# A change to a kernel

A Trainium2 kernel in raw Bass. Each change is traced through the code before it is run; then its result is given, and at the end why.

## The inputs

The reference program's inputs, by name, type and shape:

~~~text
x: float32 [8, 512, 512]
ctx_1024: float32 [8, 120, 512]
g_xattn: float32 [1]
g_ffn: float32 [1]
L0_xattn_Wq: float32 [512, 512]
L0_xattn_bq: float32 [512]
L0_xattn_Wk: float32 [512, 512]
L0_xattn_bk: float32 [512]
L0_xattn_Wv: float32 [512, 512]
L0_xattn_bv: float32 [512]
L0_xattn_We: float32 [8, 512, 512]
L0_xattn_be: float32 [8, 512]
L0_xattn_Wo: float32 [512, 512]
L0_xattn_bo: float32 [512]
L0_ffn_w_gate: float32 [512, 8]
L0_ffn_w_expert: float32 [512, 512]
L0_ffn_b_expert: float32 [512]
~~~

## The kernel

This version passes the check below. Parts that the changes do not touch are left out, as marked.

~~~python
from contextlib import ExitStack
import concourse.bass as bass
from concourse import mybir
F32 = mybir.dt.float32
F32R = mybir.dt.float32r
F16 = mybir.dt.float16
BF16 = mybir.dt.bfloat16
U32 = mybir.dt.uint32
ALU = mybir.AluOpType
ACT = mybir.ActivationFunctionType
AX = mybir.AxisListType
P = 128
B, S, D = 8, 512, 512
SK = 120
H, DK = 16, 32
NE = 8
CAP = 100
NT = S // P
NK = D // P
HJ = P // DK
HALF = B // 2
SH = S // 2
QK_SCALE = 16.0
V_SCALE = 16.0
ATTN_SCALE = 4.0
RDEN_SCALE = 64.0
MIX_SCALE = 64.0
FFN_SCALE = 64.0
GATE_SCALE = 64.0
# ... lines 30 to 35 stand in the diff
STACK = 3 * DK + 1
NW = 8
CT = (B * SK + P - 1) // P
WARM_FIRST, WARM_UNITS = 6, 7
TABLE_SCALE = 64.0
ACT_STACKS = ((2, 0), (2, 1))
STACK_DMAS = 3 * HJ - len(ACT_STACKS)
FAR = 1.0e6
def build(nc, x, ctx, g_xattn, g_ffn, Wq, bq, Wk, bk, Wv, bv, We, be, Wo, bo, w_gate, w_expert, b_expert, out):
    assert x.shape == (B, S, D) and ctx.shape == (B, SK, D) and H * DK == D
# ... lines 46 to 50 left out
    k_scratch = nc.dram_tensor("k_scratch", (B, 3 * DK, HJ, NK * SK), F16, kind="Internal").ap()
    with ExitStack() as st:
        def sb(name, shape, dt):
            return st.enter_context(nc.sbuf_tensor(name, shape, dt))
        def sem(name):
            return st.enter_context(nc.semaphore(name))
        xb = sb("xb", [P, NX, NT, D], F32)
        wqT_hi = sb("wqT_hi", [P, NK, D], F16)
        wqT_lo = sb("wqT_lo", [P, NK, D], F16)
        mixT_hi = sb("mixT_hi", [P, NK, D], F16)
        mixT_lo = sb("mixT_lo", [P, NK, D], F16)
        with nc.sbuf_tensor("wkT_hi", [P, NK, D], F16) as wkT_hi, nc.sbuf_tensor("wkT_lo", [P, NK, D], F16) as wkT_lo:
            pass
        v_all = sb("v_all", [SK, B, D], F32)
        k_hi = sb("k_hi", [P, B, NK, SK], F16)
        mix_bias = sb("mix_bias", [P, D], F32)
        ident = sb("ident", [P, P], F32)
        tri = sb("tri", [P, P], BF16)
        ones_bf = sb("ones_bf", [P, P], BF16)
# ... lines 70 to 75 stand in the diff
        wg_over = sb("wg_over", [P, NE], F32)
        bv_bc = sb("bv_bc", [SK, D], F32)
        ctx_last = sb("ctx_last", [P, 2, NK, SK], F16)
        wgc = sb("wgc", [P, NK, DK], F32)
        wog = sb("wog", [P, NK, DK], F32)
        cb_col = sb("cb_col", [P, 1], F32)
        route_hi = sb("route_hi", [P, 2, NK, DK], F16)
        route_both = sb("route_both", [P, 2, NK, DK], F16)
        part_x = sb("part_x", [P, 2, S], F32)
        partT = sb("partT", [P, S], F32)
# ... lines 86 to 91 left out
        tanh_g = sb("tanh_g", [P, 2], F32)
        mix_scale = sb("mix_scale", [P, 1], F32)
        gate_scale = sb("gate_scale", [P, 1], F32)
        be_col = sb("be_col", [P, NK], F32)
        be_hi = sb("be_hi", [P, NK], F16)
# ... lines 97 to 102 stand in the diff
        rank8 = sb("rank8", [P, NT, NE], F32)
        table = sb("table", [CAP, NW, NE], F32)
        b_bc = sb("b_bc", [P, D], F32)
        base_cnt = sb("base_cnt", [P, 2, NT, NE], BF16)
        bn_raw = sb("bn_raw", [P, 2, NT, 6], F32)
# ... lines 108 to 112 left out
        with ExitStack() as pro:
# ... lines 114 to 117 left out
            woT_hi = pb("woT_hi", [P, NK, D], F16)
            woT_lo = pb("woT_lo", [P, NK, D], F16)
            sum_hi = pb("sum_hi", [P, NK, D], F16)
            sum_lo = pb("sum_lo", [P, NK, D], F16)
            be_sb = pb("be_sb", [NE, D], F32)
            bo_bc = pb("bo_bc", [P, D], F32)
# ... lines 124 to 126 left out
        attn_hi = sb("attn_hi", [P, NK, S], F16)
        attn_lo = sb("attn_lo", [P, NK, S], F16)
        rden = sb("rden", [P, SH], F32)
        rden_hi = sb("rden_hi", [P, SH], F16)
        rden_both = sb("rden_both", [P, SH], F16)
        xn_hi = sb("xn_hi", [P, NK, NT, P], F16)
        xn_lo = sb("xn_lo", [P, NK, NT, P], F16)
        with ExitStack() as pro:
            ctx_raw = pb("ctx_raw", [P, CT, D], F32)
            ctxT_hi = pb("ctxT_hi", [P, NK, B * SK], F16)
            ctxT_lo = pb("ctxT_lo", [P, NK, B * SK], F16)
            k_lo = pb("k_lo", [P, B, NK, SK], F16)
        xn = sb("xn", [P, NT, D], F32)
        xnT_hi = sb("xnT_hi", [P, NK, S], F16)
        xnT_lo = sb("xnT_lo", [P, NK, S], F16)
        k_stack = sb("k_stack", [P, 2, HJ, NK * SK], F16)
        q_hi = sb("q_hi", [P, NK, S], F16)
        q_lo = sb("q_lo", [P, NK, S], F16)
        q_stack = sb("q_stack", [P, HJ, NK, S], F16)
        neg_max = sb("neg_max", [P, NT, HJ, NK], F32)
        shift = sb("shift", [H, S], F16)
# ... lines 148 to 158 left out
        place_hot = sb("place_hot", [P, NT, CAP], F16)
        word = sb("word", [P, NT, NW], F16)
        entry = sb("entry", [P, NT, NW, NE], F16)
# ... lines 162 to 178 left out
        ps = st.enter_context(nc.psum_tensor("ps", [P, 8, 512], F32))
        quad = ps[:, 0:4, :]
        num_b, den_b, g0_b, g1_b = (ps[:, i, :] for i in range(4, 8))
        pair_b = (g1_b, g0_b)
        s_const = sem("s_const")
# ... lines 184 to 189 stand in the diff
        s_tanh = sem("s_tanh")
        s_wt = {n: [sem(f"s_{n}{i}") for i in range(NK)] for n in ("wkT", "wvT", "wqT", "woT")}
        s_raw = [sem(f"s_raw{i}") for i in range(5)]
        s_ctx = [sem(f"s_ctx{i}") for i in range(CT)]
        s_pt = sem("s_pt")
# ... lines 195 to 242 left out
        s_x2t = [[sem(f"s_x2t{part}{pair}") for part in ("h", "l")] for pair in range(2)]
        s_rowt = [[sem(f"s_rowt{part}{pair}") for part in ("h", "l")] for pair in range(2)]
# ... lines 245 to 281 left out
        s_to = sem("s_to")
        s_sca = sem("s_sca")
        s_x2h = sem("s_x2h")
        s_x2l = sem("s_x2l")
        s_lm = sem("s_lm")
# ... lines 287 to 294 stand in the diff
            n_dve = sum(u["dve"] is not None for u in units) + (dve is not None)
            done = ([(s_pa, n_act)] if act else []) + ([(s_pv, n_dve)] if dve else [])
            i = len(units)
            if late:
                bank = (4, 7, 6, 4, 7, 6)[i - late[0]]
                before = next(u["done"] for u in reversed(units) if u["bank_no"] == bank)
            else:
                bank, before = i % 8, units[i - 8]["done"] if i >= 8 else []
            units.append(dict(pe=pe, needs=list(needs), free=before, bank=ps[:, bank, :], bank_no=bank,
                              act=act, dve=dve, done=done))
            made[name] = done
        def needs_of(*names):
            return [w for n in names for w in made[n]]
        def copy_evac(i, dst, view):
            if i % 2 == 0:
                return dict(act=lambda e, b: e.activation(dst, view(b), ACT.Copy))
            return dict(dve=lambda e, b: e.tensor_copy(dst, view(b)))
        def pair_evac(hi, lo, view, scale):
            return dict(act=lambda e, b: e.activation(hi, view(b), ACT.Copy, scale=scale),
                        dve=lambda e, b: e.scalar_tensor_tensor(out=lo, in0=view(b), scalar=scale,
                                                                in1=hi, op0=ALU.mult, op1=ALU.subtract))
        def turn(src_of, n, cols, rows):
            def pe(e, b):
                for i in range(n):
                    ins = e.transpose(b[0:rows, i * cols:(i + 1) * cols], src_of(i), ident[0:cols, 0:cols])
                return ins
            return pe
        consts = [(s_set, 3)]
        slots = [r_[:, :, :] for r_ in raw] + [xb[:, 2, :, :], xb[:, 3, :, :]]
        slot_of = {"wkT": 0, "wvT": 1, "wqT": 2, "woT": 3, "we0": 4,
# ... lines 325 to 332 left out
        def ctx_unit(t):
            n = ctx_tile(t).stop - t * P
            unit(("ctxT", t), turn(lambda i: ctx_raw[0:n, t, i * P:(i + 1) * P], NK, n, P),
                 consts + [(s_ctx[t], 16)],
                 **pair_evac(ctxT_hi[:, :, ctx_tile(t)], ctxT_lo[:, :, ctx_tile(t)],
                             lambda b: b[:, 0:NK * n].rearrange("p (k s) -> p k s", k=NK), 1.0))
        def weight_units(name, whole=None, pair=None, scale=1.0):
            for i in range(NK):
# ... lines 341 to 343 left out
                if pair is None:
                    evac = copy_evac(i, whole[:, :, cols], view)
                else:
                    evac = pair_evac(pair[0][:, :, cols], pair[1][:, :, cols], view, scale)
                unit((name, i), pe, consts + [(s_wt[name][i], 16)], **evac)
# ... lines 349 to 358 left out
        def k_units(half, between=()):
            lo_b, hi_b = half * HALF, (half + 1) * HALF
            for g in range(NK):
                def pe(e, b, g=g):
                    return products3(e, b[:, 0:HALF * SK],
                                     lambda p, k: (wkT_hi, wkT_lo)[p][:, k, g * P:(g + 1) * P],
                                     lambda p, k: (ctxT_hi, ctxT_lo)[p][:, k, lo_b * SK:hi_b * SK],
                                     [made[n][1] for n in ctx_tiles(lo_b, hi_b)] if (half, g) == (0, 0) else None)
                needs = needs_of(*[("wkT", k) for k in range(NK)], *ctx_tiles(lo_b, hi_b), "bias")
                if (half, g) == (0, 0):
                    needs = needs_of(*[("wkT", k) for k in range(NK)], "bias") + [made[n][0] for n in ctx_tiles(lo_b, hi_b)]
                unit(("k", half, g), pe, needs,
                     act=lambda e, b, g=g: e.activation(
                         k_hi[:, lo_b:hi_b, g, :], b[:, 0:HALF * SK].rearrange("p (b s) -> p b s", s=SK),
                         ACT.Identity, bias=bias_cols[:, NK + g:NK + g + 1]),
                     dve=lambda e, b, g=g: e.scalar_tensor_tensor(
                         out=k_lo[:, lo_b:hi_b, g, :], in0=b[:, 0:HALF * SK].rearrange("p (b s) -> p b s", s=SK),
                         scalar=bias_cols[:, NK + g:NK + g + 1], in1=k_hi[:, lo_b:hi_b, g, :],
                         op0=ALU.add, op1=ALU.subtract))
                if g < len(between):
                    between[g]()
        def v_unit(b_):
# ... lines 381 to 384 left out
            def pe(e, b):
                return products3(e, b[0:SK, :], rows_of, lambda p, k: (mixT_hi, mixT_lo)[p][:, k, :])
            unit(("v", b_), pe,
                 needs_of(*[("wvT", k) for k in range(NK)], *ctx_tiles(b_, b_ + 1)) + [(s_const, 16 * N_CONST)]
                 + ([(s_last, 2)] if b_ == B - 1 else []),
                 dve=lambda e, b: e.scalar_tensor_tensor(out=v_all[:, b_, :], in0=b[0:SK, :], scalar=1.0 / V_SCALE,
                                                          in1=bv_bc[:, :], op0=ALU.mult, op1=ALU.add))
# ... lines 392 to 410 stand in the diff
        def gates_unit():
            def pe(e, b):
# ... lines 413 to 427 stand in the diff
                    ins = e.matmul(b[n * DK:(n + 1) * DK, :], wgc[:, n, :], slots[slot_of["woT"]][:, n, :],
# ... lines 429 to 445 stand in the diff
                    e.matmul(b[0:2 * NE, 0:1], wog[:, o, 0:2 * NE], be_col[:, o:o + 1], start=(o == 0), stop=False)
                for n in range(NK):
                    ins = e.matmul(b[0:2 * NE, 0:1], wgc[:, n, 0:2 * NE], bias_cols[:, 2 * NK + n:2 * NK + n + 1],
                                   start=False, stop=(n == NK - 1))
                return ins
            unit("cb", pe, needs_of("wog", "be_col", "bias"),
                 dve=lambda e, b: e.tensor_copy(cb_col[0:2 * NE, :], b[0:2 * NE, 0:1]))
        def bias_part_unit():
            def pe(e, b):
                for n, (i, w) in enumerate(((be_hi, woT_hi), (be_hi, woT_lo), (be_lo, woT_hi))):
                    for o in range(NK):
                        ins = e.matmul(b[o * DK:(o + 1) * DK, :], i[:, o:o + 1].to_broadcast([P, DK]), w[:, o, :],
# ... lines 458 to 470 stand in the diff
                steps = [(o, i, j) for o in range(NK) for i, j in ((0, 0), (0, 1), (1, 0))]
                for n, (o, i, j) in enumerate(steps):
                    ins = e.matmul(b[:, :], left(i, o), right[j][:, o, :], start=(n == 0), stop=(n == len(steps) - 1))
                return ins
            wo = (woT_hi, woT_lo)
            for k in range(NK):
                def pe(e, b, k=k):
                    return three(e, b, lambda i, o: (sum_hi, sum_lo)[i][:, o, k * P:(k + 1) * P], wo)
                unit(("mix", k), pe, needs_of(*[("woT", o) for o in range(NK)]) + [(s_sumh, 1), (s_suml, k + 1)]
                     + ([(s_qhi, 3 + k), (s_qlo, 3 + k)] if k < 2 else []),
                     act=lambda e, b, k=k: e.activation(mixT_hi[:, k, :], b, ACT.Copy, scale=mix_scale[:, 0:1]),
                     dve=lambda e, b, k=k: e.scalar_tensor_tensor(
                         out=mixT_lo[:, k, :], in0=b, scalar=mix_scale[:, 0:1], in1=mixT_hi[:, k, :],
                         op0=ALU.mult, op1=ALU.subtract))
        def gate_units():
            def pe(e, b):
                for o in range(NK):
                    ins = e.matmul(b[o * DK:(o + 1) * DK, :], wog[:, o, :], w_sum[:, o, :], start=True, stop=True)
                return ins
            unit("gateT", pe, needs_of("wog", "mix_bias") + [(s_ws, NE - 1)],
                 act=lambda e, b: e.activation(partT[:, :], b[:, :], ACT.Copy, scale=gate_scale[:, 0:1]))
        def x_unit(t):
            cols = slice(t * P, (t + 1) * P)
            unit(("x", t), turn(lambda k: xn[:, t, k * P:(k + 1) * P], NK, P, P), consts + [(s_xn, t + 1)],
                 **pair_evac(xnT_hi[:, :, cols], xnT_lo[:, :, cols], lambda b: b.rearrange("p (k s) -> p k s", k=NK), 1.0))
        weight_units("wkT", pair=(wkT_hi, wkT_lo), scale=QK_SCALE)
        unit("bias", turn(lambda i: bias_rows[:, :], 1, 3 * NK, P), consts + [(s_bqk, 16 * 3)],
             dve=lambda e, b: e.tensor_tensor(bias_cols[:, :], b[:, 0:3 * NK], bias_unit[:, :], ALU.mult))
        for t in range(HALF + 1):
            ctx_unit(t)
        k_units(0, [lambda t=t: ctx_unit(t) for t in range(HALF + 1, CT)])
        weight_units("wvT", pair=(mixT_hi, mixT_lo), scale=V_SCALE)
# ... lines 503 to 509 stand in the diff
        gate_out_rows_unit()
        for b_ in range(1, B - 1):
            v_unit(b_)
            if b_ == 3:
# ... lines 514 to 522 left out
        N_FIRST = len(units)
        FIRST_ACT = sum(u["act"] is not None for u in units)
        FIRST_DVE = sum(u["dve"] is not None for u in units)
        Q_BANK_DONE = next(u["done"] for u in reversed(units) if u["bank_no"] == 7)
# ... lines 527 to 530 left out
        N_LATE = len(units) - N_FIRST
        N_ACT = sum(u["act"] is not None for u in units)
        N_DVE = sum(u["dve"] is not None for u in units)
        last_turn = {n: 1 + max(i for i, u in enumerate(units) if u["done"] == made[(n, NK - 1)])
                     for n in ("wkT", "wvT", "wqT", "woT")}
        last_turn["woT"] = 1 + max(i for i, u in enumerate(units) if u["done"] == made["wogT"])
        CTX_TURNED = 1 + max(i for i, u in enumerate(units) if u["done"] == made[("ctxT", CT - 1)])
        last_k = {h: made[("k", h, NK - 1)] for h in range(2)}
# ... lines 539 to 579 left out
        def _(e):
            def load(dst, src, s):
                e.dma_start(dst, src).then_inc(s, 16)
            def w_view(w):
                return w.rearrange("(t p) d -> p t d", p=P)
            def load_tiles(n, w):
                for i in range(NK):
                    load(slots[slot_of[n]][:, i, :], w[i * P:(i + 1) * P, :], s_wt[n][i])
# ... lines 588 to 596 stand in the diff
            load(bv_bc[:, :], bv.partition_broadcast(SK), s_const)
            load_tiles("woT", Wo)
            load(xb[:, 0, :, :], x_rows[0], s_x[0])
            for ex in range(NE):
                name, slot = f"we{ex}", slot_of[f"we{ex}"]
# ... lines 602 to 609 left out
                load(slots[slot], w_view(We[ex]), s_raw[slot])
                if ex == 2:
                    load(xb[:, 1, :, :], x_rows[1], s_x[1])
                    load(bo_bc[:, :], bo.partition_broadcast(P), s_bo)
                    load(b_bc[:, :], b_expert.partition_broadcast(P), s_bex)
            e.wait_ge(s_pt, last_turn["woT"])
            load(xb[:, 2, :, :], x_rows[2], s_x[2])
# ... lines 617 to 623 left out
            def store_tiles(b, tiles):
                for t in tiles:
                    e.wait_ge(s_x1, 4 * b + t + 1)
                    load(out_rows[b][:, t, :], xb[:, b % NX, t, :], s_st)
            def turn_pairs(dst, src, ready, s_):
                for pair in range(2):
                    for part in range(2):
                        e.wait_ge(ready[part][0], ready[part][1] + 2 * pair + 2)
                        e.dma_start(dst[part][:, 8 * pair:8 * (pair + 1), :],
                                    src[part].rearrange("p x c -> p (x c)")[:, 8 * P * pair:8 * P * (pair + 1)],
                                    transpose=True).then_inc(s_[pair][part], 16)
            first_units_over(e)
            for r in range(-1, B):
                if ok(r + 1):
                    slot = (r + 1) % 2
                    e.wait_ge(s_sc, 4 * max(0, r))
                    load(k_stack[0:3 * DK, slot, :, :], k_scratch[r + 1], s_ks[slot])
# ... lines 641 to 681 left out
        def _(e):
# ... lines 683 to 697 left out
            e.wait_ge(s_set, 1)
# ... lines 699 to 704 left out
            e.wait_ge(s_set, SET)
# ... lines 706 to 713 left out
            def scores(b, g):
                if g == 0:
                    e.wait_ge(s_setv, SETV - 2)
                    e.wait_ge(s_set, SET + 2)
# ... lines 718 to 743 left out
            def value_sums(b, g):
# ... lines 745 to 748 left out
                for j in range(HJ):
                    row = slice(j * DK, (j + 1) * DK)
                    col = g * P + j * DK
# ... lines 752 to 756 left out
            def gate_mix(b, _):
                if b == 0:
# ... lines 759 to 761 left out
                    fold(e, g0_b).then_inc(s_mg, 1)
# ... lines 763 to 790 left out
            def q_steps(b, g, steps_of):
                col = slice(g * P, (g + 1) * P)
# ... lines 793 to 999 left out
        def _(e):
            def act(out_, in_, func=ACT.Copy, **kw):
                return e.activation(out_, in_, func, **kw)
            for i, b_ in enumerate((bq, bk, bo)):
                e.dma_start(bias_rows[i * NK:(i + 1) * NK, :], b_.rearrange("(t p) -> t p", p=P)).then_inc(s_bqk, 16)
            def store_k(half):
                for s_, n in last_k[half]:
                    e.wait_ge(s_, n)
                for part, src in enumerate((k_hi, k_hi, k_lo)):
                    for j in range(HJ):
                        bs = slice(half * HALF, (half + 1) * HALF)
                        e.dma_start(k_scratch[bs, part * DK:(part + 1) * DK, j, :].rearrange("b d s -> d b s"),
                                    src[j * DK:(j + 1) * DK, bs, :, :].rearrange("d b g s -> d b (g s)")
                                    ).then_inc(s_kst, 16)
            def prepare(_, i):
                u = units[i]
                if u["act"] is not None:
# ... lines 1017 to 1022 left out
            def first_rows():
                e.wait_ge(*made["gates"][0])
                act(mix_scale[:, :], tanh_g[:, 0:1], scale=MIX_SCALE / (NE * SUM_SCALE * OUT_SCALE)).then_inc(s_tanh, 1)
                act(gate_scale[:, :], tanh_g[:, 0:1], scale=MIX_SCALE / NE).then_inc(s_tanh, 1)
                e.wait_ge(s_tanh, 2)
                e.wait_ge(s_pt, CTX_TURNED)
                e.wait_ge(s_x0s, 2)
# ... lines 1030 to 1036 stand in the diff
                prepare(0, i)
                if i >= 4 and units[i - 4]["done"] == made[("k", 0, NK - 1)]:
                    store_k(0)
            first_units_over(e)
            def sum_high(_, __):
                e.wait_ge(s_ws, NE - 1)
                act(sum_hi[:, :, :], w_sum[:, :, :], scale=SUM_SCALE).then_inc(s_sumh, 1)
            def rden_high(b, _):
                e.wait_ge(s_rec, b + 1)
                e.wait_ge(s_bc, 4 * b)
                act(rden_hi[:, :], rden[:, :], scale=hi_sign[:, 0:1]).then_inc(s_rhi, 1)
            def shift_row(b, _):
                e.wait_ge(s_mt, b + 1)
                e.wait_ge(s_rsh, 16 * b)
                act(shift[:, :], den_b[0:H, :], scale=1.0 / SHIFT_UNIT).then_inc(s_sh, 1)
                if b == B - 1:
                    e.wait_ge(s_sh, B)
                    e.wait_ge(s_sc, 4 * b)
                    e.dma_start(q_stack[3 * DK:STACK, :, :, :].rearrange("o j g s -> o (j g) s"),
# ... lines 1056 to 1061 left out
            def exp(b, g):
# ... lines 1063 to 1066 left out
                act(probs[:, g % 2, :, :], quad[0:SK, :, :], ACT.Exp,
                    scale=1.0 / (QK_SCALE * QK_SCALE * float(DK) ** 0.5)).then_inc(s_ex, 1)
# ... lines 1069 to 1073 left out
            def stack_q(b, i):
                part, j = ACT_STACKS[i]
                e.wait_ge(s_qhi, 4 * b + 4)
                e.wait_ge(s_sc, 4 * b)
                act(q_stack[part * DK:(part + 1) * DK, j, :, :],
                    q_hi[j * DK:(j + 1) * DK, :, :]).then_inc(s_rsk, 1)
            def value_out(b, g):
# ... lines 1081 to 1083 left out
                act(attn[:, g, :], value_bank(b, g), scale=1.0 / RDEN_SCALE).then_inc(s_num, 1)
            def route_x_out(b, _):
                e.wait_ge(s_px, b + 1)
                e.wait_ge(s_pte, max(0, b - 1))
                act(part_x[:, b % 2, :], route_bank(b)).then_inc(s_pxe, 1)
# ... lines 1089 to 1091 left out
            def expert_high(b, _):
                if b == B - 1:
                    e.wait_ge(s_we, 16)
                    e.wait_ge(s_q, 4 * B)
                    act(wqT_hi[:, :, :], xb[:, B % NX, :, :], scale=FFN_SCALE).then_inc(s_wehi, 1)
            def gate_mix_high(b, _):
                if b == 0:
                    e.wait_ge(s_mg, 1)
                    for part in (route_hi, route_both):
                        act(part[:, 1, :, NE:2 * NE],
                            g0_b[:, 0:NK * NE].rearrange("p (k e) -> p k e", k=NK),
                            scale=ATTN_SCALE * MIX_SCALE).then_inc(s_mgh, 1)
# ... lines 1104 to 1159 left out
        def _(e):
            e.memset(wgc[:, :, :], 0.0).then_inc(s_setv, 1)
            e.memset(den_sel[:, :], 0.0).then_inc(s_setv, 1)
            e.wait_ge(s_setv, 2)
            for h in range(2):
                first = h * (NK * DK + DK // 2)
                e.memset(den_sel[:, first:first + NK * (DK + 1)].rearrange("p (g c) -> p g c", g=NK)[:, :, 0:DK // 2:NK],
                         1.0 / (ATTN_SCALE * RDEN_SCALE)).then_inc(s_setv, 1)
            e.wait_ge(s_set, 3)
            for h in range(2):
                row_of = ident[:, :].rearrange("p (j h c g) -> p h c g j", h=2, c=NK, g=NK)
                e.tensor_tensor(head_sel[:, h, :, :].rearrange("p g (j d) -> p g j d", d=DK),
                                row_of[:, h, 0, :, :].unsqueeze(3).to_broadcast([P, NK, HJ, DK]),
                                row_of[:, h, 1, :, :].unsqueeze(3).to_broadcast([P, NK, HJ, DK]),
                                ALU.add).then_inc(s_setv, 1)
            e.tensor_reduce(low_row[:, :], ident[:, :].rearrange("p (m o g) -> p o m g", o=2, g=NK)[:, 1, :, :],
                            AX.XY, ALU.add).then_inc(s_setv, 1)
            e.wait_ge(s_setv, 7)
            e.tensor_scalar(hi_sign[:, :], low_row[:, :], 2.0, -1.0, ALU.mult, ALU.add).then_inc(s_setv, 1)
            e.tensor_reduce(gate_sum[:, :], ident[:, :].rearrange("p (k h c) -> p c k h", k=NK, h=2),
                            AX.XY, ALU.add).then_inc(s_setv, 1)
            e.wait_ge(s_setv, 9)
            for half, unit_of in enumerate((1.0 / GATE_SCALE, 1.0 / (ATTN_SCALE * MIX_SCALE))):
                cols = slice(half * NE, (half + 1) * NE)
                e.tensor_scalar(gate_sum[:, cols], gate_sum[:, cols], unit_of, None, ALU.mult).then_inc(s_setv, 1)
            for part in (route_hi, route_both):
                e.memset(part[:, :, :, :], 0.0).then_inc(s_setv, 1)
            e.memset(cb_col[:, :], 0.0).then_inc(s_setv, 1)
# ... lines 1188 to 1193 stand in the diff
                if b:
                    e.wait_ge(s_mv1, 4 * b)
                e.bn_stats(bn_raw[:, 0, t, :], xb[:, b % NX, t, :]).then_inc(s_bn1, 1)
            def moments1(b, _):
# ... lines 1198 to 1203 stand in the diff
                    e.wait_ge(s_pt, i + 1)
                    if u["act"] is not None:
                        e.wait_ge(*u["done"][0])
                    u["dve"](e, u["bank"]).then_inc(s_pv, 1)
            def normalise1(b, t):
# ... lines 1209 to 1212 left out
                e.tensor_scalar(xn[:, t, :], xb[:, b % NX, t, :], mv[:, b % 2, t, 0:1], rstd[:, b % 2, t:t + 1],
                                ALU.subtract, ALU.mult).then_inc(s_xn, 1)
            def x_lo(b, t):
                e.wait_ge(s_xhi, 4 * (b - 1) + t + 1)
                e.wait_ge(s_xtl, 16 * (b - 1))
# ... lines 1218 to 1223 stand in the diff
                    for part in (route_hi, route_both):
                        e.tensor_scalar(part[:, 0, :, 0:NE], wgc[:, :, NE:2 * NE], GATE_SCALE, None,
                                        ALU.mult).then_inc(s_route, 1)
                    e.wait_ge(s_route, 2)
                    e.scalar_tensor_tensor(out=route_both[:, 0, :, 2 * NE:3 * NE], in0=wgc[:, :, NE:2 * NE], scalar=GATE_SCALE,
                                           in1=route_hi[:, 0, :, 0:NE], op0=ALU.mult,
                                           op1=ALU.subtract).then_inc(s_route, 1)
                if units[i]["done"] == made[("k", 1, 1)]:
# ... lines 1232 to 1234 left out
                if units[i]["done"] == made[("v", 5)]:
# ... lines 1236 to 1239 left out
            def sum_low(_, k):
                e.wait_ge(s_sumh, 1)
                cols = slice(k * P, (k + 1) * P)
                e.scalar_tensor_tensor(out=sum_lo[:, :, cols], in0=w_sum[:, :, cols], scalar=SUM_SCALE,
                                       in1=sum_hi[:, :, cols], op0=ALU.mult, op1=ALU.subtract).then_inc(s_suml, 1)
            def scale_bias(_, __):
                e.wait_ge(*made["gates"][0])
                e.wait_ge(*made["mix_bias"][0])
                e.wait_ge(*made["cb"][0])
                e.tensor_scalar(mix_bias[:, :], mix_bias[:, :], tanh_g[:, 0:1], None, ALU.mult).then_inc(s_setv, 1)
                e.tensor_scalar(cb_col[0:2 * NE, :], cb_col[0:2 * NE, :], tanh_g[0:2 * NE, 0:1], ATTN_SCALE * MIX_SCALE,
                                ALU.mult, ALU.mult).then_inc(s_setv, 1)
# ... lines 1252 to 1256 left out
            def rden_low(b, _):
                e.wait_ge(s_rhi, b + 1)
                e.wait_ge(s_rec, b + 1)
                e.scalar_tensor_tensor(out=rden_both[:, :], in0=rden[:, :], scalar=low_row[:, 0:1],
                                       in1=rden_hi[:, :], op0=ALU.mult, op1=ALU.subtract).then_inc(s_rlo, 1)
# ... lines 1262 to 1264 left out
            def x1_tile(b, t):
# ... lines 1266 to 1268 left out
                e.scalar_tensor_tensor(out=row, in0=pair_b[t % 2], scalar=1.0 / (ATTN_SCALE * MIX_SCALE), in1=row,
                                       op0=ALU.mult, op1=ALU.add).then_inc(s_x1, 1)
# ... lines 1271 to 1283 left out
            def normalise2(b, t):
# ... lines 1285 to 1287 left out
                e.tensor_scalar(xn[:, t, :], xb[:, b % NX, t, :], known[:, b % 2, t, 2:3],
                                known[:, b % 2, t, 1:2], ALU.subtract, ALU.mult).then_inc(s_x2n, 1)
            def q_low(b, g):
                e.wait_ge(s_qhi, 4 * b + g + 1)
                e.scalar_tensor_tensor(out=q_lo[:, g, :], in0=pair_b[g % 2], scalar=bias_cols[:, g:g + 1],
                                       in1=q_hi[:, g, :], op0=ALU.add, op1=ALU.subtract).then_inc(s_qlo, 1)
            def maxima(b, g):
                e.wait_ge(s_ms, 4 * b + g + 1)
                e.wait_ge(s_mt, b)
                e.tensor_reduce(neg_max[:, :, :, g], quad[:, :, 0:NT * SK].rearrange("p j (t s) -> p t j s", t=NT),
                                AX.X, ALU.max, negate=True).then_inc(s_mx, 1)
# ... lines 1299 to 1305 left out
            def route_sum(b, _):
                e.wait_ge(s_setv, SETV)
# ... lines 1308 to 1310 left out
                e.scalar_tensor_tensor(out=partT[:, :], in0=num_b, scalar=cb_col[:, 0:1], in1=part_x[:, b % 2, :],
                                       op0=ALU.add, op1=ALU.add).then_inc(s_pte, 1)
            def logit_sum(b, _):
# ... lines 1314 to 1317 left out
                e.tensor_tensor(l_raw[:, :, :], l_raw[:, :, :], lg[:, :, 1, :], ALU.add).then_inc(s_lraw, 1)
# ... lines 1319 to 1325 left out
            def choose(b, _):
# ... lines 1327 to 1332 left out
                for t in range(NT):
                    nxt = base_cnt[:, b % 2, t + 1, :] if t + 1 < NT else base_cnt[:, (b + 1) % 2, 0, :]
                    ins = e.tensor_tensor(nxt, base_cnt[:, b % 2, t, :], choice[:, t, :], ALU.add)
# ... lines 1336 to 1344 left out
            def gate_mix_low(b, _):
                if b == 0:
                    e.wait_ge(s_mgh, 2)
                    e.scalar_tensor_tensor(out=route_both[:, 1, :, 3 * NE:4 * NE],
                                           in0=g0_b[:, 0:NK * NE].rearrange("p (k e) -> p k e", k=NK),
                                           scalar=ATTN_SCALE * MIX_SCALE, in1=route_hi[:, 1, :, NE:2 * NE],
                                           op0=ALU.mult, op1=ALU.subtract).then_inc(s_mgl, 1)
            def expert_low(b, half):
# ... lines 1353 to 1356 left out
                e.scalar_tensor_tensor(out=wqT_lo[:, k, :], in0=xb[:, B % NX, k, :], scalar=FFN_SCALE,
                                       in1=wqT_hi[:, k, :], op0=ALU.mult, op1=ALU.subtract).then_inc(s_welo, 1)
# ... lines 1359 to 1375 left out
            def enter_rows(b, _):
                e.wait_ge(s_set, SET)
# ... lines 1378 to 1396 left out
            def add_words(words):
                cols = slice(words.start * NE, words.stop * NE)
                tab = table[:, words, :].rearrange("p w e -> p (w e)")
                e.tensor_tensor(tab, table_b[0:CAP, cols], tab, ALU.add).then_inc(s_tab, 1)
# ... lines 1401 to 1446 left out
            def row_index(b, _):
# ... lines 1448 to 1452 left out
                e.scalar_tensor_tensor(out=row_ix[:, :], in0=far[:, :], scalar=-1.0, in1=row_one[:, :],
                                       op0=ALU.add, op1=ALU.add).then_inc(s_row, 1)
# ... lines 1455 to 1463 left out
            def row_lo(_, x_):
                e.wait_ge(s_thi, x_ + 1)
                if x_ >= 4:
                    e.wait_ge(s_xtl, 16 * (B - 1))
                    e.tensor_tensor(row_parts[1][0:CAP, x_ - 4, :], row_n[:, x_ % 4, :], row_parts[0][0:CAP, x_ - 4, :],
                                    ALU.subtract).then_inc(s_tlo, 1)
# ... lines 1470 to 1472 left out
                e.tensor_tensor(xnT_lo[:, :, tok], bank, xnT_hi[:, :, tok],
                                ALU.subtract).then_inc(s_tlo, 1)
            def row_bias(_, x_):
# ... lines 1476 to 1478 left out
                e.scalar_tensor_tensor(out=rows[:, x_, :], in0=b_bc[0:CAP, :], scalar=bias_coef[:, x_:x_ + 1],
                                       in1=rows[:, x_, :], op0=ALU.mult, op1=ALU.add).then_inc(s_rb, 1)
            def row_out(_, x_):
                e.wait_ge(s_tmm, x_ + 1)
                e.wait_ge(s_rb, x_ + 1)
                e.scalar_tensor_tensor(out=rows[:, x_, :], in0=quad[0:CAP, x_ % 4, :], scalar=coef[:, x_:x_ + 1],
                                       in1=rows[:, x_, :], op0=ALU.mult, op1=ALU.add).then_inc(s_to, 1)
            def last_attn_low(b, g):
# ... lines 1487 to 1489 left out
                e.tensor_tensor(attn_lo[:, g, :], attn[:, g, :], attn_hi[:, g, :],
                                ALU.subtract).then_inc(s_alo, 1)
            def x2_lo(_, t):
                e.wait_ge(s_x2h, t + 1)
                e.tensor_tensor(x2_parts[1][:, t, :], xn[:, t, :], x2_parts[0][:, t, :], ALU.subtract).then_inc(s_x2l, 1)
# ... lines 1495 to 1502 left out
            def last_bias(b, t):
# ... lines 1504 to 1507 left out
                e.scalar_tensor_tensor(out=row, in0=b_bc[:, :], scalar=last_gate[:, t:t + 1], in1=row,
                                       op0=ALU.mult, op1=ALU.add).then_inc(s_lb, 1)
            def last_out(b, t):
# ... lines 1511 to 1514 left out
                e.scalar_tensor_tensor(out=row, in0=quad[:, t, :], scalar=last_coef[:, t:t + 1], in1=row,
                                       op0=ALU.mult, op1=ALU.add).then_inc(s_lo, 1)
# ... lines 1517 to 1536 left out
        def _(e):
            n = [0]
            def made_const(ins):
                n[0] += 1
                ins.then_inc(s_set, 1)
            made_const(e.memset(ones_bf[:, :], 1.0))
            made_const(e.memset(ident[:, :], 0.0))
            e.wait_ge(s_set, 2)
            made_const(e.affine_select(out=ident[:, :], in_=ident[:, :], compare_op=ALU.not_equal, fill=1.0,
# ... lines 1546 to 1553 stand in the diff
                              allow_small_or_imprecise_dtypes=True))
            made_const(e.iota(tile_iota[:, :], pattern=[[1, NT]], base=0, channel_multiplier=0,
                              allow_small_or_imprecise_dtypes=True))
            made_const(e.iota(line_iota[:, :], pattern=[[0, NT]], base=1, channel_multiplier=1,
                              allow_small_or_imprecise_dtypes=True))
            made_const(e.iota(rank8[:, :, :], pattern=[[0, NT], [-1, NE]], base=NE, channel_multiplier=0,
                              allow_small_or_imprecise_dtypes=True))
            made_const(e.memset(table[:, :, :], 0.0))
            made_const(e.memset(base_cnt[:, :, :, :], 0.0))
            made_const(e.memset(pos_half[:, :], 0.5))
            e.wait_ge(s_set, n[0])
            made_const(e.tensor_scalar(word[:, :, 0], line_iota[:, :], 0.0, None, ALU.add))
            assert n[0] == SET
            def rsqrt(done_mv, s_ve, s_rs, mean_var, tmp, dst, half_c):
                e.tensor_scalar(tmp, mean_var, EPS, None, ALU.add).then_inc(s_ve, 1)
# ... lines 1569 to 1591 left out
            def sum_we(ex):
# ... lines 1593 to 1599 left out
                e.tensor_tensor(w_sum[:, :, :], first, slots[slot_of[f"we{ex}"]], ALU.add).then_inc(s_ws, 1)
# ... lines 1601 to 1615 left out
            for i in range(2):
                made_const(e.memset(k_stack[3 * DK:STACK, i, :, :], SHIFT_UNIT))
                e.wait_ge(s_set, n[0])
            def attn_low(b, g):
# ... lines 1620 to 1622 left out
                e.tensor_tensor(attn_lo[:, g, :], attn[:, g, :], attn_hi[:, g, :],
                                ALU.subtract).then_inc(s_alo, 1)
            def add_bias(b, _):
                e.wait_ge(s_setv, SETV)
                e.wait_ge(s_xn, 4 * b + 4)
                for t in range(NT):
                    row = xb[:, b % NX, t, :]
                    ins = e.tensor_tensor(row, row, mix_bias[:, :], ALU.add)
# ... lines 1631 to 1686 left out
~~~

## The check

Each version is built for the chip and then run in the instruction-level simulator with its race detector on. The run must end, and the outputs must be finite and agree with the reference within bounds. A version can fail by a data race, a semaphore race, a deadlock, NaN or inf, wrong values, a read of memory that it has not written, or a refusal by the build. The simulator fills memory that was never written with NaN and refuses most reads of bytes that still belong to an earlier tile.

## Change 1, to the kernel above

~~~diff
--- before.py
+++ after.py
@@ -30,6 +30,7 @@
 SUM_SCALE = 16.0
 OUT_SCALE = 64.0
 BIAS_SCALE = 16.0
+PART_SCALE = 1.0 / 16.0
 SHIFT_UNIT = 1024.0
 EPS = 1e-5
 NX = 4
@@ -70,6 +71,7 @@
         den_sel = sb("den_sel", [SK, 2 * NK * DK + 24], F32)
         head_sel = sb("head_sel", [P, 2, NK, P], F16)
         gate_sum = sb("gate_sum", [P, 2 * NE], F32)
+        gate_sum16 = sb("gate_sum16", [P, 2 * NE], F16)
         low_row = sb("low_row", [P, 1], F32)
         hi_sign = sb("hi_sign", [P, 1], F32)
         wg = sb("wg", [P, NK, NE], F32)
@@ -97,6 +99,7 @@
         be_lo = sb("be_lo", [P, NK], F16)
         neg_half = sb("neg_half", [P, NT], F32)
         ones_col = sb("ones_col", [P, 1], F32)
+        ones_16 = sb("ones_16", [P, 1], F16)
         place_iota = sb("place_iota", [P, CAP], F32)
         tile_iota = sb("tile_iota", [P, NT], F32)
         line_iota = sb("line_iota", [P, NT], F32)
@@ -184,6 +187,10 @@
         s_bo = sem("s_bo")
         s_last = sem("s_last")
         s_bqk = sem("s_bqk")
+        s_wg = sem("s_wg")
+        s_wgo = sem("s_wgo")
+        s_beh = sem("s_beh")
+        s_bel = sem("s_bel")
         s_gates = sem("s_gates")
         s_set = sem("s_set")
         s_setv = sem("s_setv")
@@ -287,8 +294,10 @@
         s_lc = sem("s_lc")
         s_lo = sem("s_lo")
         s_ls = sem("s_ls")
-        SET, SETV, N_CONST = 15, 19, 3
-        wg_rows = part_x[0:NK, :, :].rearrange("k a s -> k (a s)").rearrange("k (p e) -> k p e", e=NE)
+        SET, SETV, N_CONST = 16, 20, 2
+        be_parts = [a[0:NE, 1, :] for a in (sum_hi, sum_lo)]
+        bias_parts = [a[:, 0, :] for a in (sum_hi, sum_lo)]
+        wog_parts = [a[:, 2, :] for a in (sum_hi, sum_lo)]
         units, made, late = [], {}, []
         def unit(name, pe, needs=(), act=None, dve=None):
             n_act = sum(u["act"] is not None for u in units) + (act is not None)
@@ -392,19 +401,19 @@
         def be_unit():
             def col(e, b):
                 for k in range(NK):
-                    ins = e.matmul(b[:, k:k + 1], be_sb[:, k * P:(k + 1) * P], ones_col[0:NE, :],
-                                   start=True, stop=True)
+                    for part in be_parts:
+                        ins = e.matmul(b[:, k:k + 1], part[:, k * P:(k + 1) * P], ones_16[0:NE, :],
+                                       start=(part is be_parts[0]), stop=(part is be_parts[1]))
                 return ins
             def parts(e, b):
-                e.tensor_scalar(be_col[:, :], b[:, 0:NK], 1.0 / NE, None, ALU.mult)
-                return e.scalar_tensor_tensor(out=be_lo[:, :], in0=b[:, 0:NK], scalar=BIAS_SCALE / NE, in1=be_hi[:, :],
-                                              op0=ALU.mult, op1=ALU.subtract)
-            unit("be_col", col, [(s_const, 16 * N_CONST), (s_set, 5)],
-                 act=lambda e, b: e.activation(be_hi[:, :], b[:, 0:NK], ACT.Copy, scale=BIAS_SCALE / NE), dve=parts)
+                e.tensor_scalar(be_col[:, :], b[:, 0:NK], 1.0 / BIAS_SCALE, None, ALU.mult)
+                return e.tensor_tensor(be_lo[:, :], b[:, 0:NK], be_hi[:, :], ALU.subtract)
+            unit("be_col", col, [(s_beh, 1), (s_bel, 1), (s_set, 6)],
+                 act=lambda e, b: e.activation(be_hi[:, :], b[:, 0:NK], ACT.Copy), dve=parts)
         def gate_mean_unit():
             def mean(e, b):
                 return e.matmul(b[:, 0:NE], ones_col[:, 0:1].to_broadcast([P, P]), wg_over[:, :], start=True, stop=True)
-            unit("wg_mean", mean, needs_of("wg") + [(s_set, 5)],
+            unit("wg_mean", mean, [(s_wgo, 1), (s_set, 5)],
                  dve=lambda e, b: e.scalar_tensor_tensor(
                      out=wgc[:, :, NE:2 * NE], in0=b[:, 0:NE].unsqueeze(1).to_broadcast([P, NK, NE]),
                      scalar=-1.0 / D, in1=wg[:, :, :], op0=ALU.mult, op1=ALU.add))
@@ -413,15 +422,6 @@
                 return e.matmul(b[:, 0:2], ones_col[0:1, 0:1].to_broadcast([1, P]), gates[0:1, 0:2], start=True, stop=True)
             unit("gates", pe, [(s_gates, 16 * 2), (s_set, 5)],
                  act=lambda e, b: e.activation(tanh_g[:, :], b[:, 0:2], ACT.Tanh))
-        def gate_rows_unit():
-            def pe(e, b):
-                for i in range(NE):
-                    ins = e.transpose(b[:, i * NK:(i + 1) * NK], wg_rows[:, :, i], ident[0:NK, 0:NK])
-                return ins
-            def copy_and_sum(e, b):
-                e.tensor_copy(wg[:, :, :], b[:, 0:NE * NK].rearrange("p (e k) -> p k e", e=NE))
-                return e.tensor_reduce(wg_over[:, :], b[:, 0:NE * NK].rearrange("p (e k) -> p e k", e=NE), AX.X, ALU.add)
-            unit("wg", pe, consts + [(s_const, 16 * N_CONST)], dve=copy_and_sum)
         def gate_out_rows_unit():
             def pe(e, b):
                 for n in range(NK):
@@ -429,17 +429,23 @@
                                    start=True, stop=True)
                 return ins
             unit("wogT", pe, needs_of("wg_mean") + [(s_wt["woT"][i], 16) for i in range(NK)],
-                 act=lambda e, b: e.activation(partT[:, :], b[:, :], ACT.Copy))
+                 **pair_evac(*wog_parts, lambda b: b[:, :], GATE_SCALE))
+        def fold_parts(e, b):
+            for k in range(NK):
+                for part in wog_parts:
+                    ins = e.matmul(b[:, k * NE:(k + 1) * NE], part[:, k * P:(k + 1) * P], gate_sum16[:, NE:2 * NE],
+                                   start=(part is wog_parts[0]), stop=(part is wog_parts[1]))
+            return ins
         def fold(e, b):
             for k in range(NK):
                 ins = e.matmul(b[:, k * NE:(k + 1) * NE], partT[:, k * P:(k + 1) * P], gate_sum[:, NE:2 * NE],
                                start=True, stop=True)
             return ins
         def gate_out_unit():
-            unit("wog", fold, needs_of("wogT") + [(s_setv, 11)],
+            unit("wog", fold_parts, needs_of("wogT") + [(s_setv, SETV - 2)],
                  dve=lambda e, b: e.tensor_scalar(wog[:, :, NE:2 * NE],
                                                   b[:, 0:NK * NE].rearrange("p (o e) -> p o e", o=NK),
-                                                  ATTN_SCALE * MIX_SCALE, None, ALU.mult))
+                                                  ATTN_SCALE * MIX_SCALE * PART_SCALE / GATE_SCALE, None, ALU.mult))
         def gate_bias_unit():
             def pe(e, b):
                 for o in range(NK):
@@ -458,13 +464,17 @@
                                        start=(n == 0), stop=(n == 2))
                 return ins
             unit("bias_part", pe, needs_of("be_col", "wog", *[("woT", k) for k in range(NK)]),
-                 act=lambda e, b: e.activation(partT[:, :], b[:, :], ACT.Copy))
+                 **pair_evac(*bias_parts, lambda b: b[:, :], 1.0 / OUT_SCALE))
         def mix_bias_unit():
-            unit("mix_bias", lambda e, b: e.matmul(b[:, :], ones_col[:, 0:1].to_broadcast([P, P]), partT[:, :],
-                                                   start=True, stop=True),
+            def pe(e, b):
+                for part in bias_parts:
+                    ins = e.matmul(b[:, :], ones_16[:, 0:1].to_broadcast([P, P]), part,
+                                   start=(part is bias_parts[0]), stop=(part is bias_parts[1]))
+                return ins
+            unit("mix_bias", pe,
                  needs_of("bias_part") + [(s_bo, 16)],
                  dve=lambda e, b: e.scalar_tensor_tensor(out=mix_bias[:, :], in0=b[:, :],
-                                                         scalar=1.0 / (DK * BIAS_SCALE * OUT_SCALE), in1=bo_bc[:, :],
+                                                         scalar=1.0 / (DK * BIAS_SCALE), in1=bo_bc[:, :],
                                                          op0=ALU.mult, op1=ALU.add))
         def mix_units():
             def three(e, b, left, right):
@@ -503,7 +513,7 @@
         def gate_and_mean():
             gates_unit()
             gate_mean_unit()
-        k_units(1, [gate_rows_unit, be_unit, gate_and_mean])
+        k_units(1, [be_unit, gate_and_mean])
         weight_units("wqT", pair=(wqT_hi, wqT_lo), scale=QK_SCALE)
         weight_units("woT", pair=(woT_hi, woT_lo), scale=OUT_SCALE)
         v_unit(0)
@@ -588,9 +598,9 @@
             load_tiles("wkT", Wk)
             for t in range(CT):
                 load(ctx_raw[0:ctx_tile(t).stop - t * P, t, :], ctx_flat[ctx_tile(t), :], s_ctx[t])
-            load(wg_rows.rearrange("k p e -> k (p e)"), w_gate.rearrange("(k p) e -> k (p e)", p=P), s_const)
             load(be_sb[:, :], be, s_const)
             load_tiles("wvT", Wv)
+            load(wg[:, :, :], w_gate.rearrange("(k p) e -> p k e", p=P), s_wg)
             load_tiles("wqT", Wq)
             load(gates[:, 0:1], g_xattn.partition_broadcast(1), s_gates)
             load(gates[:, 1:2], g_ffn.partition_broadcast(1), s_gates)
@@ -1030,7 +1040,12 @@
                 for t in range(NT):
                     act(xn[:, t, :], xb[:, 0, t, :], ACT.Identity, scale=rstd[:, 0, t:t + 1],
                         bias=x0_shift[:, t:t + 1]).then_inc(s_xn, 1)
+            def be_part_high():
+                e.wait_ge(s_const, 16)
+                act(be_parts[0], be_sb[:, :], scale=BIAS_SCALE / NE).then_inc(s_beh, 1)
             for i in range(N_FIRST):
+                if units[i]["done"] == made[("wvT", 2)]:
+                    be_part_high()
                 if units[i]["done"] == made["wogT"]:
                     store_k(1)
                     first_rows()
@@ -1188,6 +1203,8 @@
             e.memset(wog[:, :, :], 0.0).then_inc(s_setv, 1)
             e.memset(bias_unit[:, 0:2 * NK], QK_SCALE).then_inc(s_setv, 1)
             e.memset(bias_unit[:, 2 * NK:3 * NK], 1.0).then_inc(s_setv, 1)
+            e.wait_ge(s_setv, 11)
+            e.tensor_scalar(gate_sum16[:, :], gate_sum[:, :], 1.0 / PART_SCALE, None, ALU.mult).then_inc(s_setv, 1)
             e.wait_ge(s_setv, SETV - 2)
             def stats1(b, t):
                 e.wait_ge(s_x[b % NX], 16 * (b // NX + 1))
@@ -1198,6 +1215,13 @@
                 for t in range(NT):
                     e.wait_ge(s_bn1, 4 * b + t + 1)
                     e.bn_aggr(mv[:, b % 2, t, :], bn_raw[:, 0, t, :]).then_inc(s_mv1, 1)
+            def be_part_low():
+                e.wait_ge(s_beh, 1)
+                e.scalar_tensor_tensor(out=be_parts[1], in0=be_sb[:, :], scalar=BIAS_SCALE / NE, in1=be_parts[0],
+                                       op0=ALU.mult, op1=ALU.subtract).then_inc(s_bel, 1)
+            def gate_over():
+                e.wait_ge(s_wg, 16)
+                e.tensor_reduce(wg_over[:, :], wg[:, :, :].rearrange("p k e -> p e k"), AX.X, ALU.add).then_inc(s_wgo, 1)
             def prepare(_, i):
                 u = units[i]
                 if u["dve"] is not None:
@@ -1218,6 +1242,9 @@
                 e.tensor_tensor(xn_lo[:, :, t, :], xn[:, t, :].rearrange("p (k s) -> p k s", k=NK),
                                 xn_hi[:, :, t, :], ALU.subtract).then_inc(s_xlo, 1)
             for i in range(N_FIRST):
+                if units[i]["done"] == made[("wvT", 2)]:
+                    be_part_low()
+                    gate_over()
                 prepare(0, i)
                 if units[i]["done"] == made["wg_mean"]:
                     e.wait_ge(*made["wg_mean"][0])
@@ -1546,8 +1573,9 @@
                                        base=0, pattern=[[-1, P]], channel_multiplier=1))
             made_const(e.memset(neg_half[:, :], -0.5))
             made_const(e.memset(ones_col[:, :], 1.0))
+            made_const(e.memset(ones_16[:, :], 1.0))
             made_const(e.memset(tri[:, :], 1.0))
-            e.wait_ge(s_set, 6)
+            e.wait_ge(s_set, 7)
             made_const(e.affine_select(out=tri[:, :], in_=tri[:, :], compare_op=ALU.is_ge, fill=0.0,
                                        base=0, pattern=[[1, P]], channel_multiplier=-1))
             made_const(e.iota(place_iota[:, :], pattern=[[1, CAP]], base=1, channel_multiplier=0,
~~~

### Trace

1. Hunks in order.
 - Constants: `PART_SCALE = 1/16`.
 - New SBUF: `gate_sum16` [P,16] F16, 32 bytes; `ones_16` [P,1] F16, 2 bytes.
 - New semaphores: `s_wg`, `s_wgo`, `s_beh`, `s_bel`.
 - `SET` 15→16, `SETV` 19→20, `N_CONST` 3→2. `wg_rows` goes; `be_parts`, `bias_parts`, `wog_parts` alias chunks 1, 0, 2 of `sum_hi`/`sum_lo`.
 - `be_unit`: fp16 parts; `be_hi`/`be_lo` scaling moves.
 - `gate_mean_unit` waits on `s_wgo`. `gate_rows_unit` is removed.
 - `gate_out_rows_unit` evacuates into `wog_parts`; `fold_parts` is new; `fold` stays.
 - `bias_part`/`mix_bias` use `bias_parts` and `ones_16`.
 - `k_units(1, ...)` has two fillers, not three.
 - SP queue: `wg` is loaded directly on `s_wg`, after `wvT`.
 - ACT: `be_part_high`. DVE: `gate_sum16`, `be_part_low`, `gate_over`. GpSimd: `ones_16` memset, wait 6→7.

2. `s_set` count on GpSimd. `ones_bf` 1, `ident` 2, affine 3, `neg_half` 4, `ones_col` 5, `ones_16` 6, `tri` 7, then `e.wait_ge(s_set, 7)`. Affine on `tri` is 8, `place_iota` 9, `tile_iota` 10, `line_iota` 11, `rank8` 12, `table` 13, `base_cnt` 14, `pos_half` 15, `word` 16. `assert n[0] == SET` holds at 16. Does value 6 really imply `ones_16` is written? The memsets are on one engine whose increments come on completion; GpSimd is strict FIFO, and the skill page says a later instruction may start on a core before others finish, but completion of each requires all eight cores. In-order FIFO per core means instruction 6 completes no earlier than 5. The passing unit used `(s_set, 5)` for `ones_col` in the same form. `be_col` waits 6, `wg_mean` and `gates` wait 5 for `ones_col`. `mix_bias` needs `bias_part`, which needs `be_col`, so PE has already passed 6. Closed.

3. `s_setv` count on DVE. Two memsets (2), `den_sel` loops (4), `head_sel` (6), `low_row` (7), `hi_sign` and `gate_sum` (9), two `tensor_scalar` (11), `route_hi`/`route_both` memsets (13), `cb_col` (14), `wog` (15), `bias_unit` twice (17), `gate_sum16` (18). `scale_bias` adds 2, giving 20 = `SETV`. `e.wait_ge(s_setv, SETV - 2)` is 18. So PE's `SETV - 2` in `scores` is 18, reached by the prologue. `e.wait_ge(s_setv, 11)` precedes the read of `gate_sum`; later memsets may have completed, but DVE is strict FIFO, so 11 means the first eleven are done. Closed.

4. `gate_sum16` values: after the scaling, `gate_sum[:, NE:2*NE]` is 1/(ATTN_SCALE*MIX_SCALE) = 1/256; times 16 is 1/16. Columns 0:8 are 1/64·16 = 1/4. All exact in fp16. `wog` previously was fold·256. Now the parts carry GATE_SCALE = 64, the selector carries 16 more, and the factor is 256·(1/16)/64 = 1/4. Product: 64·(16/256)·S/4 = 4·S/4 = S. Old: S/256·256 = S. Agreement. The unit waits `SETV - 2` = 18, covering `gate_sum16`.

5. Is fp16 range or precision a problem in `wog_parts`? `pair_evac` gives hi = fp16(64·v) and lo = the fp32 remainder rounded, about 21 bits. v is a sum over weights of `wgc` times Wo; magnitudes are ordinary, so 64·v stays far below 65504. The later `fold` for `gate_mix` still reads `partT`: who writes it? `gate_units` writes `partT` for "gateT" by ACT with `gate_scale`, as before. The removed writers of `partT` ("wogT", "bias_part") had no other printed readers than `fold` and `mix_bias`, both re-pointed. Closed.

6. `be_unit` scaling. Parts hold BIAS_SCALE/NE·be = 2·be. The PSUM column is 2·sum(be). `be_col` wanted sum/8; 2·sum/16 = sum/8. `be_hi` wanted 16/8·sum = 2·sum, now the plain copy; `be_lo` = b − `be_hi`. Consistent. `ones_16[0:NE, :]` is [8,1] against stationary `[8,128]`; both fp16, K = 8, both start at partition 0. In each column, `start` is on part 0 and `stop` on part 1. The next column's `start` clears the bank's bits, but the previous column's group has already ended, so no partial sum is lost.

7. `fold_parts` and the two-part groups: same shape, sequential start/stop per column block, legal. In `mix_bias` the moving operand is `part` [P,512] fp16 and the stationary is a broadcast of `ones_16`; K = 128. Scaling: `bias_part` value T carries BIAS_SCALE·OUT_SCALE·DK repetition; the parts hold T/64; the final scalar drops OUT_SCALE. Equal.

8. Aliasing of `sum_hi`/`sum_lo`. Chunks 0, 1 and 2 are disjoint. Who else writes the tensors? `sum_high` writes all of `sum_hi` after `s_ws >= NE - 1`; `sum_low` follows after `s_sumh`. Does `sum_high` run after PE's last read of `bias_parts`? `sum_high` is on ACT after the first-unit loop. ACT's own writes of all hi parts precede it in queue order. The PE reads are the question. `mix_bias` reads `bias_parts`, and "wog" reads chunk 2, "be_col" chunk 1. `bias_part` needs `wog` and `be_col`, so ACT's evacuation of `bias_part`, waiting on `s_pt`, follows those reads. What remains is `mix_bias`'s PE read of `sum_hi[:, 0]` against `sum_high`. The lines that place `bias_part`, `mix_bias` and the late units are left out (514 to 522, 527 to 530). What could order it: `s_ws` counts GpSimd sums whose last needs `we7`; the We slots include the `wkT`, `wvT` and `wqT` slots, and slot reuse waits are in left-out lines 602 to 609. `first_units_over(e)` on ACT stands before `def sum_high`; its body is left out, but its name and its use on SP and ACT point at a wait for the first units' completions (`FIRST_ACT`, `FIRST_DVE`). If `mix_bias` is a first unit, its DVE evacuation counts in `FIRST_DVE` and the read is closed.

9. Does memory for `sum_hi` overlap other data early? It sits in the first `pro` stack beside `be_sb`, `bo_bc`, `woT_hi`. That stack closes, and `attn_hi`, `xn_hi`, and the second stack's `ctx_raw`, `ctxT_hi` and `k_lo` may reuse bytes if allocation restarts there. The stack is freed before `attn_hi, attn_lo, rden, xn_hi, xn_lo` are allocated. Those are main-loop buffers. The second `pro` comes after them. Sizes of the first stack known: six fp16 tensors with woT pairs and sum pairs at 4096 bytes each = 16384, `be_sb` 2048, `bo_bc` 2048, plus hidden lines 114 to 117. The later set, as far as printed: `attn_hi`/`attn_lo` 4096 each, `rden` 1024, the two fp16 rows 512 each, `xn_hi`/`xn_lo` 4096 each = 18432. So the second stack starts at least 18432 past the base, while `woT`+`sum` end within 16384 if `pb` places only these from the base; the hidden lines may put other tensors (such as `raw`) first.

10. Can an overlap hurt? `sum_hi` used to be written only at `sum_high`, after the first units; now chunk 1 is written at the `wvT` 2 point, while `ctxT`/`k_lo` are live. By the printed order `woT_hi` is also written (the `woT` units, after `k_units(1)`), before `v_unit(0)` to `v_unit(6)` read `ctxT_hi`. So `woT_hi`, and `be_sb` loaded by DMA before `wvT`, already coexist with live ctx buffers. `be_sb` comes after `sum_lo` and `woT_hi` before `sum_hi`; `sum_hi`/`sum_lo` lie between two tensors that coexist with ctx. A ctx buffer of 4·8·512 = 16384 bytes or more cannot fit strictly between, and `k_lo` is 7680 bytes inside an 8192-byte gap only if starting within 512 bytes of its beginning. With `ctx_raw` first in the second stack, it would have to begin above. Contiguous bump placement puts everything of the second stack either above `be_sb` or overlapping it. Main-loop `attn_hi`/`attn_lo` do overlap, but `sum_*` were written later than this before, so those users wait already.

11. `xn`, `q_hi`, `xnT_hi` are allocated after the second stack closes, hence above that base and over ctx buffers, not over `sum_*`. `first_rows` writes `xn` before "wogT" evacuation: not `sum_*`.

12. `be_sb` readers. The load increments `s_const` 16 first; then `bv_bc` adds 16, on SP after `load_tiles("wqT")`. Now `be_part_high` waits `s_const >= 16` while two DMAs share `s_const`. Can `bv_bc`'s increments fill the 16 before `be_sb` lands? The Trainium skill's DMA page warns of precisely this: completion increments of two DMAs in flight on one semaphore mix, and an intermediate value does not say which bytes landed. Is there anything on SP between `load(be_sb...)` and `load(bv_bc...)` that waits for `be_sb`? Printed between: `load_tiles("wvT", Wv)`, the `wg` load, `load_tiles("wqT", Wq)` and two `gates` loads. `load_tiles` is printed whole and has no wait. The diff hunk shows the 588 to 596 range fully: after `gates[:, 1:2]` the next printed line is `load(bv_bc[:, :], bv.partition_broadcast(SK), s_const)`, contiguous. No wait exists.

13. Before the change, every reader of the group waited `16 * N_CONST`, that is for the full total of three loads, which only all three can reach. The `v_unit` wait, 32, is still a full total. The new wait at 16 is below the total of 32: it can be met by a mix of `be_sb` and `bv_bc` increments. Could the waits close it from ACT's side? ACT reaches `be_part_high` at ("wvT", 2), after earlier units depend on `wvT` 0 and 1 loads, on other semaphores; this does not hold back SP's `bv_bc`. SP issues all these loads ahead without waiting. So on the machine the wait at 16 can pass with some `be_sb` engines outstanding.

14. Does the check flag it? A wait that different increments can meet is the named semaphore race. The increments come from one issuing queue, and the skill states that completion is not FIFO per issuing engine. The detector would see `s_const` incremented by 16 from `bv_bc` with no order against the wait of 16 on ACT. That is structural, on every schedule: the wait's value is met at 16, and the `bv_bc` DMA is not ordered after it. Compare passing lines: `s_bqk` waited `16 * 3`, `s_gates` `16 * 2`, weight tiles one semaphore each, and `ctx` one each; `s_kst` and `s_st` waits are not printed. Each of these printed waits in the prologue takes the full total. Beside these, the new wait is the exception.

15. Remaining places. `wg` load: 32-byte runs, `s_wg` alone, one load; `gate_over` reads after 16. `wg_mean` evacuation by DVE reads `wg` after `s_wg`. `be_part_low` waits `s_beh`, and reads `be_sb` through ACT's wait. Engine order for deadlock: PE "be_col" waits `s_beh`, `s_bel`, issued at ("wvT", 2), which precedes `k_units(1)`, so no cycle. ("wvT", 2) `done` has an ACT and a DVE entry (pair gives both), unique by its counts.

16. Weighing: scales, counts and legality close. The buffer overlay closes as far as the printed lines go. The fault is `e.wait_ge(s_const, 16)` in `be_part_high` beside the unordered second `s_const` load of `bv_bc`. It arises in the first units, before any later effect; a data race on `be_sb` would be its consequence. Forecast: a semaphore race.

Verdict before the run: it fails with a semaphore race (chance of passing: 17 in 100).

### Result

The version failed with a semaphore race.

~~~text
SemaphoreRace: Activation (I-4556) waits for semaphore $100 s_const >= 16, which can be met by SP (I-64) (incremented it to 16) and also by SP (I-76) (incremented it to 32): on hardware the wait may pass after either.
~~~

## Trying a fix

Steps 12 to 14 found this fault. The Activation wait I-4556 is `e.wait_ge(s_const, 16)` in `be_part_high`; SP's I-64 and I-76 are the loads of `be_sb` and `bv_bc`. Waiting for both, `16 * N_CONST`, needs no further semaphore.

~~~diff
--- before.py
+++ after.py
@@ -1042,5 +1042,5 @@
                         bias=x0_shift[:, t:t + 1]).then_inc(s_xn, 1)
             def be_part_high():
-                e.wait_ge(s_const, 16)
+                e.wait_ge(s_const, 16 * N_CONST)
                 act(be_parts[0], be_sb[:, :], scale=BIAS_SCALE / NE).then_inc(s_beh, 1)
             for i in range(N_FIRST):
~~~

The count 32 can be reached only when both DMAs on `s_const` have given their full 16, so `be_sb` has landed in every order. SP issues both loads with no wait before them, so the larger wait adds no cycle. The main risk is a fault that the first one hid: the early writes into `sum_hi` and `sum_lo` against left-out users of those bytes, or `sum_high` against the read by `mix_bias`. A pass is more likely than not. Chance of passing: 76 in 100.

The patched version passed the check.

The run confirms that waiting for `16 * N_CONST` removes the race and that no second fault shows in the simulator; the patched version was not run on a chip. The patch cures the fault but adds more order than needed: `be_part_high`, and through `s_beh` and `s_bel` the unit `be_col`, now also wait for `bv_bc`, which they do not read. The printed lines show no further place to mend.

## Why change 1 failed

The deciding rule comes from the Trainium skill's DMA page: with two DMAs in flight on one semaphore, an intermediate value does not tell which bytes have landed. Before the change the printed waits on `s_const` asked for 48, the total of three loads.

By the skill's rule for the engine count, `be_sb` with 8 rows uses 8 engines and posts 8 at once. `bv_bc`, if split by its 120 rows, uses 15 and posts 1. If each takes the lowest-numbered engines, `be_sb` is on engines 0 to 7 and `bv_bc` on 0 to 14; the seven completions of `bv_bc` on engines 8 to 14, which carry nothing of `be_sb`, then make 16 with no `be_sb` data landed (not run). ACT, and DVE behind `s_beh`, could read stale `be_sb`, so results on a chip can be wrong.

The trace in hindsight. The forecast was right, by the real cause. Steps 12 and 13 decided it.

Step 9 is false where it counts "six fp16 tensors": `woT_hi`, `woT_lo`, `sum_hi` and `sum_lo` are four, and 4 × 4096 is the 16384 it states.

Step 8 left the `mix_bias` read against `sum_high` on left-out lines and on the name `first_units_over`. Steps 9 to 11 rested on hidden allocations. The patched version keeps that aliasing, the fp16 parts, the scales and the counts of `s_set` and `s_setv`, so the simulator accepts them; the chip is not settled by that. The trace named no second fault.

To carry over. When a change adds a wait on a semaphore that several DMAs raise, find the increments that its value does not count. Each is safe when it is ordered after the wait, or after the increments that the wait counted; queue order between two loads gives neither. Where neither order holds, add one, give the awaited load its own semaphore, or raise the wait so that it counts those increments too.
